# A change to a kernel

A Trainium2 kernel in Tile. Each change is traced through the code before it is run; then its result is given, and at the end why.

## The inputs

From the reference program:

~~~python
kernel_name = 'mk_conv_preact_d2_conv_nhwc192_62bd21'
~~~

The reference program's inputs, by name, type and shape:

~~~text
x: float32 [8, 56, 56, 192]
L0_conv_p_w: float32 [576, 192]
L0_conv_p_b: float32 [576]
L0_conv_q_w: float32 [576, 192]
L0_conv_q_b: float32 [576]
L0_conv_v_w: float32 [576, 192]
L0_conv_v_b: float32 [576]
L0_conv_o_w: float32 [192, 576]
L0_conv_o_b: float32 [192]
L0_conv_slope: float32 [1, 576]
L0_conv_t1_w0: float32 [32, 1]
L0_conv_t1_b0: float32 [32]
L0_conv_t1_ws: float32 [3, 32, 32]
L0_conv_t1_bs: float32 [3, 32]
L0_conv_t1_wo: float32 [576, 32]
L0_conv_t1_bo: float32 [576]
L0_conv_t2_w0: float32 [32, 1]
L0_conv_t2_b0: float32 [32]
L0_conv_t2_ws: float32 [3, 32, 32]
L0_conv_t2_bs: float32 [3, 32]
L0_conv_t2_wo: float32 [576, 32]
L0_conv_t2_bo: float32 [576]
L1_conv_W_in: float32 [768, 192]
L1_conv_conv_w: float32 [384, 1, 3, 3]
L1_conv_conv_b: float32 [384]
L1_conv_x_proj_weight: float32 [8, 44, 384]
L1_conv_dt_projs_weight: float32 [8, 384, 12]
L1_conv_dt_projs_bias: float32 [8, 384]
L1_conv_A_logs: float32 [3072, 16]
L1_conv_Ds: float32 [3072]
L1_conv_ln_w: float32 [384]
L1_conv_ln_b: float32 [384]
L1_conv_W_out: float32 [192, 384]
~~~

## The kernel

This version passes the check below. Parts that the changes do not touch are left out, as marked.

~~~python
from contextlib import ExitStack
import numpy as np
import concourse.bacc as bacc
import concourse.bass as bass
import concourse.tile as tile
from concourse import mybir
from concourse._compat import with_exitstack
from concourse.bass_utils import run_bass_kernel_spmd
from concourse.masks import make_identity
F32 = mybir.dt.float32
AF = mybir.ActivationFunctionType
ALU = mybir.AluOpType
PSUM = bass.MemoryType.PSUM
DRAM = bass.MemoryType.DRAM
IN_TURN = mybir.DependencyInfo(mybir.DependencyClass.Sync, mybir.DependencyReason.DATA)
HW = 56
L = HW * HW
C = 192
CP = 96
NT = 7
T = L // NT
RT = T // HW
D1 = 576
DC = 128
NCH = -(-D1 // DC)
LAGS = 2 * HW - 1
RPE = 32
LAMBDA = 0.95
DI = 384
NB = DI // 128
K = 8
N = 16
HN = N // 2
R = 12
XR = 64
NI = 10
W = 127
NG = -(-L // (4 * W))
DIRS = {
    0: (0, 0, False),
    4: (1, 0, True),
    3: (2, 1, False),
    7: (3, 1, True),
    1: (4, 2, False),
    6: (5, 2, False),
# ... lines 46 to 49 left out
def conv_kernel(ctx: ExitStack, tc: tile.TileContext, a: dict, out: bass.AP):
    nc = tc.nc
    B = out.shape[0]
    const = ctx.enter_context(tc.tile_pool(name="const", bufs=1))
    small = ctx.enter_context(tc.tile_pool(name="small", bufs=2))
    dram = ctx.enter_context(tc.tile_pool(name="dram", bufs=1, space=DRAM))
    def load(name, pool=const):
        t = pool.tile(list(a[name].shape), F32, name=name, tag=name)
        nc.sync.dma_start(t, a[name])
        return t
    ident = const.tile([128, 128], F32, name="ident")
    make_identity(nc, ident)
    gmat = load("gmat")
    eps = const.tile([128, 1], F32, name="eps")
    nc.vector.memset(eps, 1e-5)
    gstat = const.tile([CP, B, 2, 2], F32, name="gstat")
    x1d = [dram.tile([CP, 2, L], F32, name=f"x1d{b}") for b in range(B)]
    with ExitStack() as l0:
        w0 = l0.enter_context(tc.tile_pool(name="w0", bufs=1))
        big = l0.enter_context(tc.tile_pool(name="big", bufs=1))
        two = l0.enter_context(tc.tile_pool(name="two", bufs=2))
        ps = l0.enter_context(tc.tile_pool(name="ps", bufs=3, space=PSUM))
        po_pool = l0.enter_context(tc.tile_pool(name="po", bufs=1, space=PSUM))
# ... lines 73 to 75 left out
        ad = dram.tile([2, D1, LAGS], F32, name="ad")
        td = dram.tile([2, HW, D1, HW], F32, name="td")
        with tc.tile_pool(name="rpe", bufs=1) as rp:
# ... lines 79 to 82 left out
            zero = rp.tile([DC, HW - 1], F32, name="zero")
            nc.vector.memset(zero, 0.0)
            decay = rp.tile([DC, NCH, LAGS], F32, name="decay")
# ... lines 86 to 96 left out
            for ax, t in enumerate(("t1", "t2")):
                m = {n: load(f"{t}_{n}", rp) for n in ("w0", "b0", "ws", "bs", "wo", "bo")}
                r = rp.tile([RPE, LAGS], F32, name="r0", bufs=2)
                nc.scalar.activation(r, lags, AF.Relu, bias=m["b0"], scale=m["w0"])
                for i in range(3):
                    pr = ps.tile([RPE, LAGS], F32, name="pr", tag="proj")
                    nc.tensor.matmul(pr, m["ws"][:, i, :], r, start=True, stop=True)
                    r = rp.tile([RPE, LAGS], F32, name="r0", bufs=2)
                    nc.scalar.activation(r, pr, AF.Relu, bias=m["bs"][:, i : i + 1])
                for ch in range(NCH):
                    n = min(DC, D1 - ch * DC)
                    part = slice(ch * DC, ch * DC + n)
                    pa = ps.tile([DC, LAGS], F32, name="pa", tag="proj")
                    nc.tensor.matmul(pa[:n], m["wo"][:, part], r, start=True, stop=True)
                    am = rp.tile([DC, LAGS], F32, name="am", bufs=2)
# ... lines 112 to 118 left out
        lt = big.tile([120, DC, HW], F32, name="lt")
        rt = big.tile([120, DC, HW], F32, name="rt")
        for t in (lt, rt):
            nc.gpsimd.memset(t[32:64], 0.0)
        acc = big.tile([CP, 2, L], F32, name="acc")
        xn = big.tile([CP, 2, L], F32, name="xn")
        qv = big.tile([DC, L], F32, name="qv")
        o = big.tile([HW, DC, HW], F32, name="o")
        l0.enter_context(tc.manual_schedule())
        def tile_of(t):
            return slice(t * T, (t + 1) * T)
        class Stats:
            def __init__(self, mean, rstd):
                self.mean, self.rstd = mean, rstd
                self.st = small.tile([CP, 2, NT, 6], F32, name="gst")
            def add(self, x, t):
                for c in range(2):
                    nc.vector.bn_stats(self.st[:, c, t, :], x[:, c])
            def done(self):
                mv = small.tile([CP, 2, 2], F32, name="gmv")
                for c in range(2):
                    nc.vector.bn_aggr(mv[:, c, :], self.st[:, c])
                pm = ps.tile([CP, 2], F32, name="pm", tag="proj")
                nc.tensor.matmul(pm, gmat, mv[:, :, 0], start=True, stop=True)
                nc.vector.tensor_copy(self.mean, pm)
                dv = small.tile([CP, 2], F32, name="gdv")
# ... lines 145 to 147 left out
                pv = ps.tile([CP, 2], F32, name="pv", tag="proj")
                nc.tensor.matmul(pv, gmat, dv, start=True, stop=True)
                sd = small.tile([CP, 2], F32, name="gsd")
                nc.scalar.activation(sd, pv, AF.Sqrt, bias=eps[:CP])
                nc.vector.reciprocal(self.rstd, sd)
        def input_stats():
            return Stats(
                small.tile([CP, 2], F32, name="mean0"), small.tile([CP, 2], F32, name="rstd0")
            )
        def x_tile(b, t):
            return a["x"][b].rearrange("c p l -> p c l")[:, :, tile_of(t)]
        def bring(b):
            for t in range(NT):
                nc.sync.dma_start(xn[:, :, tile_of(t)], x_tile(b, t))
        def look_at(st, b, t):
            x = two.tile([CP, 2, T], F32, name="xlook", bufs=1)
            nc.sync.dma_start(x, x_tile(b, t))
            st.add(x, t)
        class Chunk:
            def __init__(self, b, ch):
                self.b, self.ch = b, ch
                self.n = min(DC, D1 - ch * DC)
                self.part = slice(ch * DC, ch * DC + self.n)
                self.p, self.g = {}, {}
            def toeplitz_in(self):
                nc.sync.dma_start(lt[0:HW, : self.n], td[0, :, self.part, :])
                nc.sync.dma_start(rt[64 : 64 + HW, : self.n], td[1, :, self.part, :])
            def project(self, w, bias, t, name, bufs):
                n = self.n
                pp = ps.tile([DC, T], F32, name="pp", tag="proj")
                for c in range(2):
                    nc.tensor.matmul(
                        pp[:n], w[:, c, self.part], xn[:, c, tile_of(t)], start=(c == 0), stop=(c == 1)
                    )
                s = two.tile([DC, T], F32, name=name, bufs=bufs)
                nc.scalar.activation(s[:n], pp[:n], AF.Silu, bias=bias[:n, self.ch : self.ch + 1])
                return s
            def qv(self, t):
                q = self.project(wq, qb, t, "q", 2)
                v = self.project(wv, vb, t, "v", 2)
                nc.vector.tensor_mul(qv[: self.n, tile_of(t)], q[: self.n], v[: self.n])
            def gate(self, t):
                self.p[t] = self.project(wp, pb, t, "p", 3)
            def turn(self, g, rows):
                n = self.n
                pt = ps.tile([HW, 4, DC], F32, name="pt", tag="turn")
                for i in range(4):
                    j = g * 4 + i
                    src = qv[:n, j * HW : (j + 1) * HW] if rows else qv[:n, j::HW]
                    nc.tensor.transpose(pt[:, i, :n], src, ident[:n, :n])
                to = rt[0:HW] if rows else lt[64 : 64 + HW]
                to = to[:, :n, g * 4 : g * 4 + 4]
                src = pt[:, :, :n].rearrange("p h d -> p d h")
                if g % 2:
                    nc.vector.tensor_copy(to, src)
                else:
                    nc.scalar.copy(to, src)
            def toeplitz(self, g):
                pz = ps.tile([HW, 8, HW], F32, name="pz", tag="turn")
                for i in range(8):
                    d = g * 8 + i
                    nc.tensor.matmul(pz[:, i, :], lt[:, d, :], rt[:, d, :], start=True, stop=True)
                if g % 2:
                    nc.vector.tensor_copy(o[:, g * 8 : g * 8 + 8, :], pz)
                else:
                    nc.scalar.copy(o[:, g * 8 : g * 8 + 8, :], pz)
            def turn_back(self, t):
                n = self.n
                pt = ps.tile([DC, T], F32, name="pt", tag="turn")
                for i in range(RT):
                    nc.tensor.transpose(
                        pt[:n, i * HW : (i + 1) * HW], o[:, :n, t * RT + i], ident[:HW, :HW]
                    )
                self.g[t] = two.tile([DC, T], F32, name="g")
                nc.vector.tensor_mul(self.g[t][:n], self.p[t][:n], pt[:n])
            def out(self, t, st):
                n = self.n
                po = po_pool.tile([CP, 2, 512], F32, name="po")
# ... lines 226 to 236 left out
        first = input_stats()
# ... lines 238 to 241 left out
        after = None
        for b in range(B):
# ... lines 244 to 251 left out
            for ch in range(NCH):
                last = ch == NCH - 1
                K_ = Chunk(b, ch)
# ... lines 255 to 295 left out
    w1 = ctx.enter_context(tc.tile_pool(name="w1", bufs=1))
    cw, cb, lnw, lnb, pxb = (load(n, w1) for n in ("conv_w", "conv_b", "ln_w", "ln_b", "px_bias"))
    an = load("A_logs", w1)
# ... lines 299 to 302 left out
    dsum = w1.tile([128, NB], F32, name="dsum")
# ... lines 304 to 306 left out
    xod = [[dram.tile([128, NB, L], F32, name=f"xo{b}_{o}") for o in range(3)] for b in range(B)]
    xcd = [dram.tile([128, NB, L], F32, name=f"xc{b}") for b in range(B)]
    ytd = [dram.tile([K, L, DI], F32, name=f"yt{b}") for b in range(B)]
    bdd = [dram.tile([2, 64 * 64 * N], F32, name=f"bd{i}") for i in range(NI)]
    with tc.tile_pool(name="none", bufs=1) as p:
        none = p.tile([128, 64 * N], F32, name="none")
# ... lines 313 to 315 left out
    def halves(t):
        return t.rearrange("p d (h w) -> p d h w", w=HW)
    for b in range(B):
        def normed(pool, t):
            x1 = pool.tile([CP, 2, T], F32, name="x1")
            nc.sync.dma_start(x1, x1d[b][:, :, t * T : (t + 1) * T])
            xn = pool.tile([CP, 2, T], F32, name="x1n")
            for c in range(2):
                nc.vector.tensor_scalar(
                    xn[:, c], x1[:, c], gstat[:, b, c, 0:1], gstat[:, b, c, 1:2], ALU.subtract, ALU.mult
                )
            return x1, xn
        with ExitStack() as st:
            one = st.enter_context(tc.tile_pool(name="prep1", bufs=1))
            pre = st.enter_context(tc.tile_pool(name="prep", bufs=2))
            pm = st.enter_context(tc.tile_pool(name="pp", bufs=4, space=PSUM))
            win = one.tile([CP, 2, 2 * DI], F32, name="win")
            nc.sync.dma_start(win, a["W_inT"])
            xp = [one.tile([128, HW + 2, HW + 2], F32, name=f"xp{d}") for d in range(NB)]
            dg = one.tile([128, NB, 9, 128], F32, name="dg")
# ... lines 336 to 342 left out
            for t in range(NT):
                _, xn = normed(pre, t)
                for d in range(NB):
                    pp = pm.tile([128, T], F32, name="pp")
# ... lines 347 to 354 left out
            xc = one.tile([128, NB, L], F32, name="xc")
            xcv = xc.rearrange("p d (h w) -> p d h w", w=HW)
            for t in range(NT):
                for d in range(NB):
                    pc = pm.tile([128, RT, HW], F32, name="pc", tag="pp")
# ... lines 360 to 375 left out
                for o in range(2):
                    xo = pre.tile([128, NB, T], F32, name=f"xo{o}")
# ... lines 378 to 388 left out
            for t in range(NT):
                xo = pre.tile([128, NB, T], F32, name="xo2", tag="xo0")
# ... lines 391 to 398 left out
        with ExitStack() as st:
            one = st.enter_context(tc.tile_pool(name="scan1", bufs=1))
            pre = st.enter_context(tc.tile_pool(name="front", bufs=2))
            blk = st.enter_context(tc.tile_pool(name="blk", bufs=5))
            hp = st.enter_context(tc.tile_pool(name="hp", bufs=4))
            cbp = st.enter_context(tc.tile_pool(name="cbp", bufs=3))
            cdp = st.enter_context(tc.tile_pool(name="cdp", bufs=3, space=DRAM))
            pb = st.enter_context(tc.tile_pool(name="pb", bufs=3, space=PSUM))
            pmisc = st.enter_context(tc.tile_pool(name="pmisc", bufs=1, space=PSUM))
            pyp = st.enter_context(tc.tile_pool(name="pyp", bufs=1, space=PSUM))
            das = [one.tile([128, 2, HN, W + 1], F32, name=f"da{i}") for i in range(4)]
            for t in das:
                nc.gpsimd.memset(t[:, :, :, 0], 0.0)
            yps = pyp.tile([W, 2, 2, 128], F32, name="yps")
            st.enter_context(tc.manual_schedule())
            weights = {}
            class Group:
                def __init__(self, k, g, i):
                    self.k, self.g, self.i = k, g, i
                    self.place, self.o, self.rev = DIRS[k]
                    self.nch = 4 if g < L // (4 * W) else 1
                    self.n = self.nch * W
                    u0 = g * 4 * W
                    self.m = min(self.n, L - u0)
                    self.p0 = L - u0 - self.m if self.rev else u0
                    self.ns = (self.nch + 1) // 2
                    self.ncs = self.nch // self.ns
                    self.w2 = self.ncs * W
                    self.cb, self.dut, self.bd = [], [], []
                    self.tag = "" if self.nch > 1 else "_last"
                def load(self):
                    if self.g == 0:
                        xpw = pre.tile([128, NB, XR], F32, name="xpw")
                        nc.sync.dma_start(xpw, a["x_proj"][:, :, self.k, :])
                        dtw = pre.tile([R + 1, DI], F32, name="dtw")
                        nc.sync.dma_start(dtw, a["dt_w"][:, self.k, :])
                        weights[self.k] = xpw, dtw
                    n, m = self.n, self.m
                    self.xs = pre.tile([128, NB, n], F32, name="xs", tag="xs" + self.tag)
                    lo = n - m if self.rev else 0
                    if m < n:
                        z = slice(0, n - m) if self.rev else slice(m, n)
                        nc.gpsimd.memset(self.xs[:, :, z], 0.0)
                    nc.sync.dma_start(
                        self.xs[:, :, lo : lo + m], xod[b][self.o][:, :, self.p0 : self.p0 + m]
                    )
                def project(self, d):
                    if d == 0:
                        self.px = pmisc.tile([XR, 512], F32, name="px", tag="misc")
                    nc.tensor.matmul(
                        self.px[:, : self.n],
                        weights[self.k][0][:, d],
                        self.xs[:, d],
                        start=(d == 0),
                        stop=(d == NB - 1),
                    )
                def projected(self):
                    self.pxs = pre.tile([XR, self.n], F32, name="pxs", tag="pxs" + self.tag)
                    src = self.px[:, : self.n]
                    if self.rev:
                        src = src[:, ::-1]
                    nc.scalar.activation(self.pxs, src, AF.Identity, bias=pxb)
                def to_dram(self):
                    self.cd = cdp.tile([2, N, 2 * W], F32, name="cd")
                    for s in range(self.ns):
                        nc.sync.dma_start(
                            self.cd[s, :, : self.w2], self.pxs[48 : 48 + N, s * self.w2 : (s + 1) * self.w2]
                        )
                def broadcast(self, s):
                    cbt = cbp.tile([128, N, 2 * W], F32, name="cbt")
                    nc.sync.dma_start(
                        cbt[:, :, : self.w2],
                        self.cd[s : s + 1, :, : self.w2].to_broadcast([128, N, self.w2]),
                    )
                    self.cb.append(cbt)
                def steps(self, d):
                    if d == 0:
                        self.delta = pre.tile([128, NB, self.n], F32, name="delta", tag="delta" + self.tag)
                    self.pd = pmisc.tile([128, 512], F32, name="pd", tag="misc")
                    nc.tensor.matmul(
                        self.pd[:, : self.n],
                        weights[self.k][1][:, d * 128 : (d + 1) * 128],
                        self.pxs[0 : R + 1],
                        start=True,
                        stop=True,
                    )
                def stepped(self, d):
                    nc.scalar.copy(self.delta[:, d], self.pd[:, : self.n])
                def softplus(self):
                    v = self.delta.rearrange("p d l -> p (d l)")
                    nc.scalar.activation(v, v, AF.Softplus)
                def all_steps(self):
                    self.delta = pre.tile([128, NB, self.n], F32, name="delta", tag="delta" + self.tag)
                    self.pd = pmisc.tile([128, 512], F32, name="pd", tag="misc")
                    for d in range(NB):
                        nc.tensor.matmul(
                            self.pd[:, d * self.n : (d + 1) * self.n],
                            weights[self.k][1][:, d * 128 : (d + 1) * 128],
                            self.pxs[0 : R + 1],
                            start=True,
                            stop=True,
                        )
                def all_stepped(self):
                    nc.scalar.activation(
                        self.delta.rearrange("p d l -> p (d l)"), self.pd[:, : NB * self.n], AF.Softplus
                    )
                def product(self, c):
                    part = slice(c * W, (c + 1) * W)
                    xs = self.xs[:, :, ::-1] if self.rev else self.xs
                    self.du = pre.tile([128, NB, W], F32, name="du")
                    nc.gpsimd.tensor_mul(self.du, self.delta[:, :, part], xs[:, :, part])
                def turn(self, c):
                    self.pt = pmisc.tile([W, 512], F32, name="pt", tag="misc")
                    for d in range(NB):
                        nc.tensor.transpose(self.pt[:, d * 128 : (d + 1) * 128], self.du[:, d], ident)
                def turned(self, c):
                    dut = blk.tile([W, DI], F32, name="dut")
                    nc.scalar.copy(dut, self.pt[:, :DI])
                    self.dut.append(dut)
                def diagonal_out(self, c):
                    image = bdd[(self.i + c) % NI]
                    for h in range(2):
                        nr = min(64, W - 64 * h)
                        to = image[h]
                        to = bass.AP(to.tensor, to.offset, [[64, N], [64 * N + 1, nr], [1, 1]])
                        u = c * W + 64 * h
                        nc.sync.dma_start(
                            to, self.pxs[32 : 32 + N, u : u + nr].rearrange("n (s o) -> n s o", o=1)
                        )
                def diagonal_in(self, c):
                    bd = blk.tile([128, N, 64], F32, name="bd")
                    nc.sync.dma_start(
                        bd.rearrange("p n j -> p (n j)"),
                        bdd[(self.i + c) % NI].rearrange("h (s x) -> (h s) x", s=64),
                    )
                    self.bd.append(bd)
                def plan(self, at):
                    f = self.first
                    if self.nch == 1:
                        for d in range(NB):
                            at("PE", f - 23, self.project, d)
                        at("ACT", f - 22, self.projected)
                        at("SP", f - 22, self.to_dram)
                        at("PE", f - 21, self.all_steps)
                        at("late", f - 20, self.all_stepped)
                        start, out = f - 18, f - 22
                    else:
                        for d in range(NB):
                            at("PE", f - 22 + d, self.project, d)
                            at("PE", f - 18 + 2 * d, self.steps, d)
                            at("ACT", f - 17 + 2 * d, self.stepped, d)
                        at("ACT", f - 19, self.projected)
                        at("SP", f - 19, self.to_dram)
                        at("late", f - 12, self.softplus)
                        start, out = f - 10, f - 19
                    for c in range(self.nch):
                        at("POOL", start + 2 * c - 1, self.product, c)
                        at("PE", start + 2 * c, self.turn, c)
                        at("ACT", start + 2 * c + 1, self.turned, c)
                        at("SP", out + 2 * c, self.diagonal_out, c)
                        at("SP", start + 2 * c + 1, self.diagonal_in, c)
            def states(half):
                return slice(half * HN, half * HN + HN)
            class Pair:
                def __init__(self, G, s, d, i):
                    self.G, self.s, self.d, self.i = G, s, d, i
                    self.ended = [None, None]
                def exps(self, half):
                    G = self.G
                    da = das[2 * (self.i % 2) + half]
                    src = G.delta[:, self.d, self.s * 2 * W : self.s * 2 * W + G.w2]
                    for n in range(HN):
                        col = half * HN + n
                        yield nc.scalar.activation(
                            da[:, : G.ncs, n, 1:],
                            src.rearrange("p (c t) -> p c t", t=W),
                            AF.Exp,
                            scale=an[:, G.k, self.d, col : col + 1],
                        )
                def summed(self):
                    G = self.G
                    if self.d == 0:
                        G.yt = pre.tile([W, 2, DI], F32, name="yt")
                    nc.scalar.copy(
                        G.yt[:, : G.ncs, self.d * 128 : (self.d + 1) * 128], yps[:, self.i % 2, : G.ncs]
                    )
                def store(self):
                    G = self.G
                    for c in range(G.ncs):
                        u = (self.s * 2 + c) * W
                        r = min(W, G.m - u)
                        first = G.g * 4 * W + u
                        nc.sync.dma_start(ytd[b][G.place, first : first + r, :], G.yt[:r, c])
            class Unit:
                def __init__(self, P, c, half):
                    self.P, self.c, self.half = P, c, half
                def products(self, turn):
                    P = self.P
                    dut, bd = P.G.dut[2 * P.s + self.c], P.G.bd[2 * P.s + self.c]
                    if turn == 0:
                        self.bx = pb.tile([128, HN, W + 1], F32, name="bx")
                    for r in range(2):
                        q = (r + turn) % 2
                        n0 = self.half * HN + 4 * q
                        nr = min(64, W - 64 * r)
                        rows = slice(64 * r, 64 * r + nr)
                        mm = nc.tensor.matmul(
                            self.bx[:, 4 * q : 4 * q + 4, 1 + 64 * r : 1 + 64 * r + nr],
                            dut[rows, P.d * 128 : (P.d + 1) * 128],
                            bd[rows, n0 : n0 + 4, :nr],
                            start=True,
                            stop=True,
                        )
                        if turn:
                            tc.add_manual_dep(mm.ins, self.between, IN_TURN, reason="bank")
                    self.last = mm.ins.name
                def turns_part(self, other):
                    tc.add_manual_dep(other.ins, self.last, IN_TURN, reason="bank")
                    self.between = other.ins.name
                def before(self):
                    P = self.P
                    if self.c:
                        prev = P.ended[self.half][:, :, W]
                    else:
                        prev = P.carry[:, P.d, states(self.half)]
                    return nc.scalar.copy(self.bx[:, :, 0], prev)
                def scan(self):
                    P = self.P
                    self.h = hp.tile([128, HN, W + 1], F32, name="h")
                    nc.vector.tensor_tensor_scan(
                        self.h.rearrange("p n t -> p (n t)"),
                        das[2 * (P.i % 2) + self.half][:, self.c].rearrange("p n t -> p (n t)"),
                        self.bx.rearrange("p n t -> p (n t)"),
                        0.0,
                        ALU.mult,
                        ALU.add,
                    )
                    P.ended[self.half] = self.h
                def keep(self):
                    P = self.P
                    nc.scalar.copy(P.carry[:, P.d, states(self.half)], self.h[:, :, W])
                def times_c(self):
                    P, G = self.P, self.P.G
                    self.hc = hp.tile([128, HN, W], F32, name="hc")
                    nc.gpsimd.tensor_tensor(
                        self.hc,
                        self.h[:, :, 1:],
                        G.cb[P.s][:, states(self.half), self.c * W : (self.c + 1) * W],
                        ALU.mult,
                    )
                def sums(self):
                    for n in range(HN):
                        nc.tensor.matmul(
                            yps[:, self.P.i % 2, self.c],
                            lhsT=self.hc[:, n],
                            rhs=ident,
                            start=(self.half == 0 and self.c == 0 and n == 0),
                            stop=(self.half == 1 and n == HN - 1),
                            is_transpose=True,
                            skip_group_check=True,
                        )
            groups = []
            for k in DIRS:
                for g in range(NG):
                    groups.append(Group(k, g, sum(G.nch for G in groups)))
            pairs, units, cb_uses = [], [], []
            for G in groups:
                G.first = len(units)
                for s in range(G.ns):
                    for d in range(NB):
                        P = Pair(G, s, d, len(pairs))
# ... lines 670 to 673 left out
            plan = {}
            def at(engine, step, call, *args):
                plan.setdefault((engine, step), []).append((call, args))
            def do(engine, step):
                calls = plan.pop((engine, step), [])
                for call, args in calls:
                    call(*args)
                return len(calls)
            for i, G in enumerate(groups):
                G.plan(at)
                at("SP", max(G.first - 34, -25), G.load)
            for i, (G, s, _) in enumerate(cb_uses):
                free = cb_uses[i - 3][2] + 2 if i >= 3 else -99
                at("SP", max(G.first + 12 * s - 15, free), G.broadcast, s)
            for step in range(-25, -2):
                for engine in ("DVE", "PE", "ACT", "late", "SP", "POOL"):
                    do(engine, step)
            exps = [(P, half, e) for P in pairs for half in range(2) for e in [P.exps(half)]]
            left = HN
            credit = 0.0
            def may_exp(t):
                if not exps:
                    return False
                P, half, _ = exps[0]
                if P.i >= 2:
                    Q = pairs[P.i - 2]
                    if t <= Q.first + 2 * Q.G.ncs - 2 + half:
                        return False
                return True
            def must_exp(t):
                if not exps:
                    return False
                P, half, _ = exps[0]
                return t >= P.first + half - 1
            def one_exp():
                nonlocal left, credit
                e = next(exps[0][2])
                credit -= 0.4
                left -= 1
                if left == 0:
                    exps.pop(0)
                    left = HN
                return e
            def unit(t):
                return units[t] if 0 <= t < len(units) else None
            carry = None
            store = None
            for t in range(-2, len(units) + 6):
                credit = min(credit, 0.0) + 2.4
                if (U := unit(t + 1)) is not None:
                    if U.P.G.g == 0 and t + 1 == U.P.G.first:
                        carry = one.tile([128, NB, N], F32, name="carry", bufs=2)
# ... lines 726 to 730 left out
                if (U := unit(t - 1)) is not None and U.c == U.P.G.ncs - 1 and U.P.G.g < NG - 1:
                    U.keep()
                    credit -= 0.1
                if store is not None:
                    store.store()
                    store = None
                if (U := unit(t - 4)) is not None and U.half and U.c == U.P.G.ncs - 1:
                    U.P.summed()
                    credit -= 0.35
                    if U.P.d == NB - 1:
                        store = U.P
                if (U := unit(t - 3)) is not None:
                    U.sums()
                credit -= 0.5 * do("ACT", t)
                if credit > 1.2:
                    for _ in range(2):
                        if may_exp(t):
                            one_exp()
                between = nc.scalar.copy(eps, eps) if t < -1 else None
                if (U := unit(t + 1)) is not None:
                    between = U.before()
                    credit -= 0.1
                if must_exp(t) or may_exp(t) and credit > 0.2:
                    between = one_exp()
                if (U := unit(t + 2)) is not None:
                    U.turns_part(between)
                while must_exp(t):
                    one_exp()
                do("DVE", t)
                if (U := unit(t)) is not None:
                    U.scan()
                do("PE", t)
                if (U := unit(t - 1)) is not None:
                    U.times_c()
                do("POOL", t)
                do("SP", t)
                while credit > 0.2 and may_exp(t):
                    one_exp()
                credit -= 3.0 * do("late", t)
            assert not (plan or exps or store)
        with ExitStack() as st:
            one = st.enter_context(tc.tile_pool(name="ln1", bufs=1))
            wk = st.enter_context(tc.tile_pool(name="ln", bufs=2))
            pm = st.enter_context(tc.tile_pool(name="lnp", bufs=2, space=PSUM))
            py = st.enter_context(tc.tile_pool(name="lny", bufs=2, space=PSUM))
            win = one.tile([CP, 2, 2 * DI], F32, name="win")
            nc.sync.dma_start(win, a["W_inT"])
            wout = one.tile([128, NB, C], F32, name="wout")
            nc.sync.dma_start(wout, a["W_outT"])
            ones = one.tile([128, 128], F32, name="ones")
            nc.vector.memset(ones, 1.0 / DI)
            for t in range(NT):
                pos = slice(t * T, (t + 1) * T)
                x1, xn = normed(wk, t)
                xc = wk.tile([128, NB, T], F32, name="xc")
                nc.sync.dma_start(xc, xcd[b][:, :, pos])
                ysum = py.tile([128, NB, 512], F32, name="ysum", tag="py")
                yv = ysum[:, :, :T].rearrange("p d (h w) -> p d h w", w=HW)
                for h0 in (0, 1, 4, 5):
                    yk = wk.tile([2 * HW, K, DI], F32, name="yk", bufs=3)
# ... lines 791 to 832 left out
                y = wk.tile([128, NB, T], F32, name="y")
# ... lines 834 to 837 left out
                p1 = pm.tile([128, T], F32, name="p1", tag="pm")
                for d in range(NB):
                    nc.tensor.matmul(p1, ones, y[:, d], start=(d == 0), stop=(d == NB - 1))
                yc = wk.tile([128, NB, T], F32, name="yc")
                for d in range(NB):
                    nc.vector.tensor_sub(yc[:, d], y[:, d], p1)
                sq = wk.tile([128, NB, T], F32, name="sq")
                nc.scalar.activation(sq, yc, AF.Square)
                p2 = pm.tile([128, T], F32, name="p2", tag="pm")
                for d in range(NB):
                    nc.tensor.matmul(p2, ones, sq[:, d], start=(d == 0), stop=(d == NB - 1))
                rs = wk.tile([128, T], F32, name="rs")
                nc.scalar.activation(rs, p2, AF.Sqrt, bias=eps)
                nc.vector.reciprocal(rs, rs)
                pz = py.tile([128, NB, 512], F32, name="pz", tag="py")
# ... lines 853 to 861 left out
                sz = wk.tile([128, NB, T], F32, name="sz", tag="sq")
# ... lines 863 to 869 left out
                po = py.tile([128, NB, 512], F32, name="po", tag="py")
# ... lines 871 to 881 left out
def _laid_out(i):
    def t(v):
        return np.ascontiguousarray(np.asarray(v, np.float32))
    def split(v, p):
        v = np.asarray(v, np.float32)
        return t(np.swapaxes(v.reshape(-1, p, *v.shape[1:]), 0, 1))
# ... lines 888 to 890 left out
    def chunks(v):
        v = np.asarray(v, np.float32)
        return split(np.concatenate([v, np.zeros((NCH * DC - D1, *v.shape[1:]), np.float32)]), DC)
# ... lines 894 to 899 left out
    for n in ("t1", "t2"):
# ... lines 901 to 904 left out
        a[f"{n}_bs"] = t(np.asarray(i[p + "bs"]).T)
        a[f"{n}_wo"] = t(np.asarray(i[p + "wo"]).T)
        a[f"{n}_bo"] = chunks(i[p + "bo"])
    p = "L1_conv_"
    a["W_inT"] = split(np.asarray(i[p + "W_in"]).T, CP)
    a["conv_w"] = split(np.asarray(i[p + "conv_w"]).reshape(DI, 9), 128)
    for n in ("conv_b", "ln_w", "ln_b"):
        a[n] = split(i[p + n], 128)
    xw = np.asarray(i[p + "x_proj_weight"], np.float32)
    padded = np.zeros((K, XR, DI), np.float32)
    padded[:, :R] = xw[:, :R]
    padded[:, 32 : 32 + N] = xw[:, R : R + N]
    padded[:, 48 : 48 + N] = xw[:, R + N :]
    a["x_proj"] = t(padded.reshape(K, XR, NB, 128).transpose(3, 2, 0, 1))
    a["px_bias"] = t((np.arange(XR) == R)[:, None])
    dw = np.asarray(i[p + "dt_projs_weight"], np.float32).transpose(2, 0, 1)
    a["dt_w"] = t(np.concatenate([dw, np.asarray(i[p + "dt_projs_bias"], np.float32)[None]], 0))
    a["A_logs"] = t(np.asarray(i[p + "A_logs"]).reshape(K, NB, 128, N).transpose(2, 0, 1, 3))
    a["Ds"] = t(np.asarray(i[p + "Ds"]).reshape(K, NB, 128).transpose(2, 0, 1))
    a["W_outT"] = split(np.asarray(i[p + "W_out"]).T, 128)
    a["gmat"] = np.kron(np.eye(CP // 6), np.full((6, 6), 1 / 6)).astype(np.float32)
    lag = np.arange(1 - HW, HW, dtype=np.float32)
    a["lags"] = t(np.broadcast_to(np.where(lag < 0, -HW - lag, lag), (RPE, LAGS)))
    return a
def kernel(**inputs):
    arrays = _laid_out(inputs)
    nc = bacc.Bacc("TRN2", target_bir_lowering=False, num_devices=1)
    aps = {
        n: nc.dram_tensor(f"in_{n}", v.shape, F32, kind="ExternalInput").ap() for n, v in arrays.items()
    }
    B = arrays["x"].shape[0]
    out = nc.dram_tensor("out_y", (B, 2, CP, L), F32, kind="ExternalOutput").ap()
# ... lines 937 to 942 left out
~~~

## The check

Each version is built for the chip and then run in the instruction-level simulator with its race detector on. The run must end, and the outputs must be finite and agree with the reference within bounds. A version can fail by a data race, a semaphore race, a deadlock, NaN or inf, wrong values, a read of memory that it has not written, or a refusal by the build. The simulator fills memory that was never written with NaN and refuses most reads of bytes that still belong to an earlier tile. Tile gives a tile its slot at its first write; tiles of one tag take their slots in the order in which the code first writes them, while other ready work may be reordered; a deadlock over slots is found when the kernel is built.

## Change 1, to the kernel above

~~~diff
--- before.py
+++ after.py
@@ -32,7 +32,7 @@
 N = 16
 HN = N // 2
 R = 12
-XR = 64
+XR = 128
 NI = 10
 W = 127
 NG = -(-L // (4 * W))
@@ -404,12 +404,15 @@
             cbp = st.enter_context(tc.tile_pool(name="cbp", bufs=3))
             cdp = st.enter_context(tc.tile_pool(name="cdp", bufs=3, space=DRAM))
             pb = st.enter_context(tc.tile_pool(name="pb", bufs=3, space=PSUM))
-            pmisc = st.enter_context(tc.tile_pool(name="pmisc", bufs=1, space=PSUM))
-            pyp = st.enter_context(tc.tile_pool(name="pyp", bufs=1, space=PSUM))
+            pacc = st.enter_context(tc.tile_pool(name="pacc", bufs=1, space=PSUM))
             das = [one.tile([128, 2, HN, W + 1], F32, name=f"da{i}") for i in range(4)]
             for t in das:
                 nc.gpsimd.memset(t[:, :, :, 0], 0.0)
-            yps = pyp.tile([W, 2, 2, 128], F32, name="yps")
+            acc = pacc.tile([128, 2, 512], F32, name="acc")
+            yps = acc[:, :, :256].rearrange("p r (i c x) -> p r i c x", i=2, c=2)
+            mis = acc[:, :, 256:]
+            def rows(r):
+                return slice(64 * r, 64 * r + 64)
             st.enter_context(tc.manual_schedule())
             weights = {}
             class Group:
@@ -424,13 +427,14 @@
                     self.ns = (self.nch + 1) // 2
                     self.ncs = self.nch // self.ns
                     self.w2 = self.ncs * W
+                    self.half = 2 * W if self.nch > 1 else W
                     self.cb, self.dut, self.bd = [], [], []
                     self.tag = "" if self.nch > 1 else "_last"
                 def load(self):
                     if self.g == 0:
                         xpw = pre.tile([128, NB, XR], F32, name="xpw")
                         nc.sync.dma_start(xpw, a["x_proj"][:, :, self.k, :])
-                        dtw = pre.tile([R + 1, DI], F32, name="dtw")
+                        dtw = pre.tile([XR, DI], F32, name="dtw")
                         nc.sync.dma_start(dtw, a["dt_w"][:, self.k, :])
                         weights[self.k] = xpw, dtw
                     n, m = self.n, self.m
@@ -442,22 +446,28 @@
                     nc.sync.dma_start(
                         self.xs[:, :, lo : lo + m], xod[b][self.o][:, :, self.p0 : self.p0 + m]
                     )
-                def project(self, d):
-                    if d == 0:
-                        self.px = pmisc.tile([XR, 512], F32, name="px", tag="misc")
-                    nc.tensor.matmul(
-                        self.px[:, : self.n],
-                        weights[self.k][0][:, d],
-                        self.xs[:, d],
-                        start=(d == 0),
-                        stop=(d == NB - 1),
-                    )
-                def projected(self):
-                    self.pxs = pre.tile([XR, self.n], F32, name="pxs", tag="pxs" + self.tag)
-                    src = self.px[:, : self.n]
+                def project(self, e):
+                    h = self.half
+                    e = self.n // h - 1 - e if self.rev else e
+                    for d in range(NB):
+                        for r in range(2):
+                            nc.tensor.matmul(
+                                mis[:, r, :h],
+                                weights[self.k][0][rows(r), d],
+                                self.xs[rows(r), d, e * h : e * h + h],
+                                start=(d == 0),
+                                stop=(d == NB - 1),
+                            )
+                def projected(self, e):
+                    h = self.half
+                    if e == 0:
+                        self.pxs = pre.tile([XR, self.n], F32, name="pxs", tag="pxs" + self.tag)
+                    src = mis[:, :, :h]
                     if self.rev:
-                        src = src[:, ::-1]
-                    nc.scalar.activation(self.pxs, src, AF.Identity, bias=pxb)
+                        src = src[:, :, ::-1]
+                    nc.vector.scalar_tensor_tensor(
+                        self.pxs[:, e * h : e * h + h], src[:, 0], pxb, src[:, 1], ALU.add, ALU.add
+                    )
                 def to_dram(self):
                     self.cd = cdp.tile([2, N, 2 * W], F32, name="cd")
                     for s in range(self.ns):
@@ -474,46 +484,59 @@
                 def steps(self, d):
                     if d == 0:
                         self.delta = pre.tile([128, NB, self.n], F32, name="delta", tag="delta" + self.tag)
-                    self.pd = pmisc.tile([128, 512], F32, name="pd", tag="misc")
-                    nc.tensor.matmul(
-                        self.pd[:, : self.n],
-                        weights[self.k][1][:, d * 128 : (d + 1) * 128],
-                        self.pxs[0 : R + 1],
-                        start=True,
-                        stop=True,
-                    )
+                    h = self.half
+                    for r in range(2):
+                        nc.tensor.matmul(
+                            mis[:, r, :h],
+                            weights[self.k][1][rows(r), d * 128 : (d + 1) * 128],
+                            self.pxs[rows(r), r * h : r * h + h],
+                            start=True,
+                            stop=True,
+                        )
                 def stepped(self, d):
-                    nc.scalar.copy(self.delta[:, d], self.pd[:, : self.n])
+                    nc.scalar.copy(
+                        self.delta[:, d].rearrange("p (r x) -> p r x", r=2), mis[:, :, : self.half]
+                    )
                 def softplus(self):
                     v = self.delta.rearrange("p d l -> p (d l)")
                     nc.scalar.activation(v, v, AF.Softplus)
                 def all_steps(self):
                     self.delta = pre.tile([128, NB, self.n], F32, name="delta", tag="delta" + self.tag)
-                    self.pd = pmisc.tile([128, 512], F32, name="pd", tag="misc")
                     for d in range(NB):
-                        nc.tensor.matmul(
-                            self.pd[:, d * self.n : (d + 1) * self.n],
-                            weights[self.k][1][:, d * 128 : (d + 1) * 128],
-                            self.pxs[0 : R + 1],
-                            start=True,
-                            stop=True,
+                        for r in range(2):
+                            part = slice(64 * r, min(64 * r + 64, self.n))
+                            nc.tensor.matmul(
+                                mis[:, r, 64 * d : 64 * d + part.stop - part.start],
+                                weights[self.k][1][rows(r), d * 128 : (d + 1) * 128],
+                                self.pxs[rows(r), part],
+                                start=True,
+                                stop=True,
+                            )
+                def all_stepped(self):
+                    for r in range(2):
+                        part = slice(64 * r, min(64 * r + 64, self.n))
+                        src = mis[:, r, : 64 * NB].rearrange("p (d x) -> p d x", d=NB)
+                        nc.scalar.activation(
+                            self.delta[:, :, part], src[:, :, : part.stop - part.start], AF.Softplus
                         )
-                def all_stepped(self):
-                    nc.scalar.activation(
-                        self.delta.rearrange("p d l -> p (d l)"), self.pd[:, : NB * self.n], AF.Softplus
-                    )
                 def product(self, c):
                     part = slice(c * W, (c + 1) * W)
                     xs = self.xs[:, :, ::-1] if self.rev else self.xs
                     self.du = pre.tile([128, NB, W], F32, name="du")
-                    nc.gpsimd.tensor_mul(self.du, self.delta[:, :, part], xs[:, :, part])
+                    eng = nc.vector if c % 2 else nc.gpsimd
+                    eng.tensor_mul(self.du, self.delta[:, :, part], xs[:, :, part])
                 def turn(self, c):
-                    self.pt = pmisc.tile([W, 512], F32, name="pt", tag="misc")
                     for d in range(NB):
-                        nc.tensor.transpose(self.pt[:, d * 128 : (d + 1) * 128], self.du[:, d], ident)
+                        for r in range(2):
+                            nc.tensor.transpose(
+                                mis[:W, r, 64 * d : 64 * d + 64], self.du[rows(r), d], ident[rows(r), rows(r)]
+                            )
                 def turned(self, c):
                     dut = blk.tile([W, DI], F32, name="dut")
-                    nc.scalar.copy(dut, self.pt[:, :DI])
+                    nc.scalar.copy(
+                        dut.rearrange("w (d r x) -> w r d x", d=NB, r=2),
+                        mis[:W, :, : 64 * NB].rearrange("w r (d x) -> w r d x", d=NB),
+                    )
                     self.dut.append(dut)
                 def diagonal_out(self, c):
                     image = bdd[(self.i + c) % NI]
@@ -534,27 +557,26 @@
                     self.bd.append(bd)
                 def plan(self, at):
                     f = self.first
+                    def turns(step, pe, engine, after, *args):
+                        assert step % 2 == 0
+                        at("PE", step, pe, *args)
+                        at(engine, step + 1, after, *args)
                     if self.nch == 1:
-                        for d in range(NB):
-                            at("PE", f - 23, self.project, d)
-                        at("ACT", f - 22, self.projected)
+                        turns(f - 24, self.project, "DVE", self.projected, 0)
                         at("SP", f - 22, self.to_dram)
-                        at("PE", f - 21, self.all_steps)
-                        at("late", f - 20, self.all_stepped)
+                        turns(f - 22, self.all_steps, "ACT", self.all_stepped)
                         start, out = f - 18, f - 22
                     else:
+                        for e in range(2):
+                            turns(f - 24 + 2 * e, self.project, "DVE", self.projected, e)
                         for d in range(NB):
-                            at("PE", f - 22 + d, self.project, d)
-                            at("PE", f - 18 + 2 * d, self.steps, d)
-                            at("ACT", f - 17 + 2 * d, self.stepped, d)
-                        at("ACT", f - 19, self.projected)
-                        at("SP", f - 19, self.to_dram)
-                        at("late", f - 12, self.softplus)
-                        start, out = f - 10, f - 19
+                            turns(f - 20 + 2 * d, self.steps, "ACT", self.stepped, d)
+                        at("SP", f - 20, self.to_dram)
+                        at("late", f - 13, self.softplus)
+                        start, out = f - 10, f - 20
                     for c in range(self.nch):
-                        at("POOL", start + 2 * c - 1, self.product, c)
-                        at("PE", start + 2 * c, self.turn, c)
-                        at("ACT", start + 2 * c + 1, self.turned, c)
+                        at("DVE" if c % 2 else "POOL", start + 2 * c - 1, self.product, c)
+                        turns(start + 2 * c, self.turn, "ACT", self.turned, c)
                         at("SP", out + 2 * c, self.diagonal_out, c)
                         at("SP", start + 2 * c + 1, self.diagonal_in, c)
             def states(half):
@@ -579,8 +601,9 @@
                     G = self.G
                     if self.d == 0:
                         G.yt = pre.tile([W, 2, DI], F32, name="yt")
+                    out = G.yt[:, : G.ncs, self.d * 128 : (self.d + 1) * 128]
                     nc.scalar.copy(
-                        G.yt[:, : G.ncs, self.d * 128 : (self.d + 1) * 128], yps[:, self.i % 2, : G.ncs]
+                        out.rearrange("w c (r x) -> w r c x", r=2), yps[:W, :, self.i % 2, : G.ncs]
                     )
                 def store(self):
                     G = self.G
@@ -601,11 +624,11 @@
                         q = (r + turn) % 2
                         n0 = self.half * HN + 4 * q
                         nr = min(64, W - 64 * r)
-                        rows = slice(64 * r, 64 * r + nr)
+                        at = slice(64 * r, 64 * r + nr)
                         mm = nc.tensor.matmul(
                             self.bx[:, 4 * q : 4 * q + 4, 1 + 64 * r : 1 + 64 * r + nr],
-                            dut[rows, P.d * 128 : (P.d + 1) * 128],
-                            bd[rows, n0 : n0 + 4, :nr],
+                            dut[at, P.d * 128 : (P.d + 1) * 128],
+                            bd[at, n0 : n0 + 4, :nr],
                             start=True,
                             stop=True,
                         )
@@ -648,15 +671,16 @@
                     )
                 def sums(self):
                     for n in range(HN):
-                        nc.tensor.matmul(
-                            yps[:, self.P.i % 2, self.c],
-                            lhsT=self.hc[:, n],
-                            rhs=ident,
-                            start=(self.half == 0 and self.c == 0 and n == 0),
-                            stop=(self.half == 1 and n == HN - 1),
-                            is_transpose=True,
-                            skip_group_check=True,
-                        )
+                        for r in range(2):
+                            nc.tensor.matmul(
+                                yps[:W, r, self.P.i % 2, self.c],
+                                lhsT=self.hc[rows(r), n],
+                                rhs=ident[rows(r), rows(r)],
+                                start=(self.half == 0 and n == 0),
+                                stop=(self.half == 1 and n == HN - 1),
+                                is_transpose=True,
+                                skip_group_check=True,
+                            )
             groups = []
             for k in DIRS:
                 for g in range(NG):
@@ -681,11 +705,11 @@
                 return len(calls)
             for i, G in enumerate(groups):
                 G.plan(at)
-                at("SP", max(G.first - 34, -25), G.load)
+                at("SP", max(G.first - 36, -26), G.load)
             for i, (G, s, _) in enumerate(cb_uses):
                 free = cb_uses[i - 3][2] + 2 if i >= 3 else -99
                 at("SP", max(G.first + 12 * s - 15, free), G.broadcast, s)
-            for step in range(-25, -2):
+            for step in range(-26, -2):
                 for engine in ("DVE", "PE", "ACT", "late", "SP", "POOL"):
                     do(engine, step)
             exps = [(P, half, e) for P in pairs for half in range(2) for e in [P.exps(half)]]
@@ -739,9 +763,9 @@
                     credit -= 0.35
                     if U.P.d == NB - 1:
                         store = U.P
+                credit -= 0.5 * do("ACT", t)
                 if (U := unit(t - 3)) is not None:
                     U.sums()
-                credit -= 0.5 * do("ACT", t)
                 if credit > 1.2:
                     for _ in range(2):
                         if may_exp(t):
@@ -756,9 +780,9 @@
                     U.turns_part(between)
                 while must_exp(t):
                     one_exp()
-                do("DVE", t)
                 if (U := unit(t)) is not None:
                     U.scan()
+                do("DVE", t)
                 do("PE", t)
                 if (U := unit(t - 1)) is not None:
                     U.times_c()
@@ -912,13 +936,16 @@
         a[n] = split(i[p + n], 128)
     xw = np.asarray(i[p + "x_proj_weight"], np.float32)
     padded = np.zeros((K, XR, DI), np.float32)
-    padded[:, :R] = xw[:, :R]
+    padded[:, :R] = padded[:, 64 : 64 + R] = xw[:, :R]
     padded[:, 32 : 32 + N] = xw[:, R : R + N]
     padded[:, 48 : 48 + N] = xw[:, R + N :]
     a["x_proj"] = t(padded.reshape(K, XR, NB, 128).transpose(3, 2, 0, 1))
-    a["px_bias"] = t((np.arange(XR) == R)[:, None])
-    dw = np.asarray(i[p + "dt_projs_weight"], np.float32).transpose(2, 0, 1)
-    a["dt_w"] = t(np.concatenate([dw, np.asarray(i[p + "dt_projs_bias"], np.float32)[None]], 0))
+    a["px_bias"] = t((np.arange(XR) % 64 == R)[:, None])
+    dtw = np.zeros((XR, K, DI), np.float32)
+    for r in (0, 64):
+        dtw[r : r + R] = np.asarray(i[p + "dt_projs_weight"], np.float32).transpose(2, 0, 1)
+        dtw[r + R] = np.asarray(i[p + "dt_projs_bias"], np.float32)
+    a["dt_w"] = dtw
     a["A_logs"] = t(np.asarray(i[p + "A_logs"]).reshape(K, NB, 128, N).transpose(2, 0, 1, 3))
     a["Ds"] = t(np.asarray(i[p + "Ds"]).reshape(K, NB, 128).transpose(2, 0, 1))
     a["W_outT"] = split(np.asarray(i[p + "W_out"]).T, 128)
~~~

### Trace

1. The diff, hunk by hunk.
 - `XR` 64→128: shapes of `xpw`, `pxs`, `x_proj`, `px_bias`.
 - `pmisc` and `pyp` become one PSUM tile `acc` [128, 2, 512]; per bank r, `yps` takes columns 0..255 and `mis` 256..511; helper `rows`.
 - `self.half` is 254 or 127; `dtw` has 128 rows.
 - `project`/`projected` work by half e, two row tiles, and add the banks on VectorE.
 - `steps`, `stepped`, `all_steps`, `all_stepped`, `turn`, `turned` use `mis`; `product` alternates engine.
 - `plan` uses `turns`: PE at an even step, reader one step later.
 - `summed` and `sums` split over r; `start` drops `self.c == 0`; `rows` in `products` becomes `at`.
 - Loads move to `first - 36`, floor -26; ACT work moves before `sums`, DVE work after `scan`.
 - Host: duplicated rows at 64, bias 1 at rows 12 and 76.

2. PSUM space. `bx` is 8·128·4 = 4096 B, two banks, three buffers: 6 banks. `acc` is 1024·4 = 4096 B, two banks. The total is 8 of 8. `yps` needs 2·2·64 = 256 columns per bank; `mis` needs at most 254. It fits.

3. Do two row tiles write one bank? `mis[:, r, ...]` and `yps[:W, r, ...]` both tie r to the bank, and operands come from `rows(r)`. Row tile 0 writes only bank 0 and row tile 1 only bank 1, in all new matmuls and transposes. No bank of `acc` is shared by the two row tiles.

4. Can a `mis` start clear the bits of an open `yps` group? The Trainium skill's PSUM page says `first_mm` clears the whole bank on the written quadrants. A `yps` group for one c opens with half 0 and closes with half 1. `sums` at step t serves unit t-3. Group sizes are 24 and 6 units, so every `first` is even and half 0 units are even: half 0 sums run at odd t, half 1 at even t. `do("PE", t)` comes after `sums` and only at even steps, as the assertion demands. Example: t=5 starts unit 2, t=6 finishes unit 3, then PE work of step 6 starts. The projection's three-d groups open and close within one call. The dropped `c == 0` is needed and right.

5. Weights and values. For r=1, `steps` contracts `pxs` rows 64..127 with `dtw` rows 64..127: rows 64..75 duplicate the step inputs, row 76 is the bias. Rows 32..63 meet zero weights in r=0. `projected` writes all 128 rows. For a reversed group, e=0 reads input half 1 reversed, giving output positions 0..253; e=1 reads half 0. The order is right. The last group has n=127: `all_steps` writes 64 then 63 columns per d, and `all_stepped` reads exactly those. `turned` maps (d, r, x) to d·128+64r+x, correct when `mis` still holds the transposes.

6. Operands of `projected`: `nc.vector.scalar_tensor_tensor(..., src[:, 0], pxb, src[:, 1], ...)`. Both tensors are views of `acc` in PSUM. The Trainium skill's PSUM page allows a VectorE instruction one PSUM tensor input; the second reads as zeros, silently. Then `pxs` would lose channels 64..127 of each 128-channel block's contraction: finite, wrong values. Whether the builder refuses this is not shown by any printed line.

7. With `mis` now one buffer without slots, does each reader come before the next writer? Formerly a `misc` tile gave each result its own lifetime. Within a full group at f: projections at f-24, f-22; steps at f-20, f-18, f-16; turns at f-10, f-8, f-6, f-4. Readers sit at the next odd step. The following full group, at f+24, projects at f and f+2. No step coincides.

8. Around the last group of a direction. L=3136 and 4W=508 give NG=7, with g=6 having `nch` 1. Groups 0..5 take 24 units each, so group 6 has first=144. It has 3 pairs of 2 units, so group 7 has first=150 (the unit loop is partly left out, but `first + 12 * s` and `2 * Q.G.ncs` fix the count). Group 6: project 120, all_steps 122, start = 144-18 = 126, so `turn(0)` is at PE 126 and `turned` at ACT 127. Group 7: `turns(f - 24 + 2 * e, self.project, ...)` gives e=0 at 150-24 = 126. Both are PE entries at step 126.

9. Does anything separate them? Plans are made in group order, so `do("PE", 126)` calls group 6's `turn(0)` and then group 7's `project(0)`. The first fills `mis[:W, r, 0:192]`; the second overwrites `mis[:, r, 0:254]` with `start=True`. Only at step 127 does `turned` copy `mis[:W, :, :192]` into `dut`. Tracked dependencies follow this program order, so `turned` waits for `project` and reads its data. There is no race, just the wrong contents: projection sums in place of transposed delta·x. The old plan put group 7's first project at 128 and gave it a new tile.

10. Effect: `dut` of group 6 feeds `products`, `scan` and `ytd` for the last 88 positions of a direction. The same occurs at each direction boundary, for seven of eight directions. All values are written and finite.

11. Remaining places. `turned` and `summed` read two banks at once, which the Trainium skill's errata page permits on trn2. `summed` of unit t-4 is at odd t, before that step's `sums`, so its group is complete. `product` on VectorE reads SBUF only and precedes its turn by a step. The first group's load at -26 precedes its project at -24. Parts of `_laid_out` and `kernel` are left out and not guessed at.

12. Weighing. The overwrite of step 9 follows from printed numbers on every schedule and gives finite wrong outputs. The two-PSUM addition points the same way on the chip's stated behaviour; a refusal by the build over that operand is the main alternative, and would be met earlier. The forecast is wrong values.

Verdict before the run: it gives wrong values (chance of passing: 4 in 100).

### Result

The version was refused by the build.

~~~text
AssertionError: scalar_tensor_tensor: in0 and in1 cannot both be in PSUM; an instruction reads at most one non-scalar input from PSUM (copy one to SBUF first)
  line 965, in kernel: conv_kernel(tc, aps, out)
  line 714, in conv_kernel: do(engine, step)
  line 704, in do: call(*args)
  line 468, in projected: nc.vector.scalar_tensor_tensor(
~~~

## Trying a fix

Step 6 found this: `in0` and `in1` of `scalar_tensor_tensor` in `projected` are `src[:, 0]` and `src[:, 1]`, both PSUM; one must pass through SBUF. Steps 8 and 9 found the hidden overwrite of `mis` at step 126; step 124 is free for group 6's `turn`.

~~~diff
--- before.py
+++ after.py
@@ -466,7 +466,7 @@
                     if self.rev:
                         src = src[:, :, ::-1]
-                    nc.vector.scalar_tensor_tensor(
-                        self.pxs[:, e * h : e * h + h], src[:, 0], pxb, src[:, 1], ALU.add, ALU.add
-                    )
+                    to = self.pxs[:, e * h : e * h + h]
+                    nc.vector.tensor_copy(to, src[:, 0])
+                    nc.vector.scalar_tensor_tensor(to, to, pxb, src[:, 1], ALU.add, ALU.add)
                 def to_dram(self):
                     self.cd = cdp.tile([2, N, 2 * W], F32, name="cd")
@@ -566,5 +566,5 @@
                         at("SP", f - 22, self.to_dram)
                         turns(f - 22, self.all_steps, "ACT", self.all_stepped)
-                        start, out = f - 18, f - 22
+                        start, out = f - 20, f - 22
                     else:
                         for e in range(2):
~~~

The sum now reads one PSUM operand, and each `mis` result is read before the next writer: group 6 uses 120, 122 and 124, group 7 starts at 126. At 123 `all_stepped` is issued before `product`, since ACT precedes POOL. Slots of `du`, `dut` and `bd` are requested two steps earlier, after their old users. SBUF grows only by what the change already added. What remains is a refusal of some new view or of the row-tiled transposes, or left-out lines. Chance of passing: 77 in 100.

The patched version passed the check.

The run confirms that the two hunks together pass; the patched version was not run on a chip. The copy takes one bank through SBUF, so the refused operand pair is gone, and the patch cures the fault. It gives up the addition in a single VectorE instruction: each half now takes two. The hunk that moves `start` was not run alone. `turns` could also be mended: its assertion tests only that a step is even, and would accept two writers of `mis` at one step.

## Why change 1 failed

The rule that decides the case is in the message, and the Trainium skill's page on PSUM states the same limit for VectorE. The [P, 1] operand `pxb` is a pointer scalar and does not count. Before the change, `projected` was one `nc.scalar.activation` with a single tensor input, since all three blocks of channels were summed in one PSUM tile.

The overwrite of steps 8 and 9 has its own rule: in a buffer without slots, only the order of the calls puts a result's reader before the next writer. The `misc` tiles gave each result its own lifetime.

On a chip. The build refuses this version, so no program exists and nothing reaches a chip.

The trace in hindsight. Step 12 went wrong. It ranked the overwrite of `mis` above the operand and treated a refusal as an "alternative". Step 6 had already found the illegal pair, but left open whether the builder looks at it. The check names "a refusal by the build" among the ways to fail, and the rule that the operand breaks was in hand. Order alone also favours this operand: the first `projected` is traced at step -23, before any result exists.

Steps 8 and 9 recount correctly: 144 - 18 and 150 - 24 are both 126. No run showed that second fault by itself. The patched version lacks it, because `turn(0)` of group 6 falls at 124, between its `all_steps` at 122 and group 7's first `project`.

Step 4 goes too far in one word: dropping `self.c == 0` is right but not needed. The start at `c` 0 clears the bits of the whole bank, a later start in `mis` clears them again, and neither sets the bits of the columns of `c` 1, so the first transpose there would overwrite without a start of its own.

To carry over. When a VectorE instruction takes two tensor inputs, trace each of them back through its views to its pool; apart from the `MATCH_VALUE_LOAD` pairs that the PSUM page exempts, two non-scalar inputs in PSUM are a build refusal, which comes before any fault in the values.
